# A change to a kernel

A Trainium2 kernel in raw Bass. Each change is traced through the code before it is run; then its result is given, and at the end why.

## The inputs

The reference program's inputs, by name, type and shape:

~~~text
x: float32 [384, 1024]
src: int32 [6528]
dst: int32 [6528]
edge_type_5: int32 [6528]
L0_gnn_edge_type_weights: float32 [4]
L0_gnn_wq: float32 [1024, 1024]
L0_gnn_bq: float32 [1024]
L0_gnn_wk: float32 [1024, 1024]
L0_gnn_bk: float32 [1024]
L0_gnn_wv: float32 [1024, 1024]
L0_gnn_bv: float32 [1024]
L0_gnn_wiq: float32 [1024, 1024]
L0_gnn_biq: float32 [1024]
L0_gnn_wik: float32 [1024, 1024]
L0_gnn_bik: float32 [1024]
L0_gnn_wiv: float32 [1024, 1024]
L0_gnn_biv: float32 [1024]
L0_gnn_wo: float32 [1024, 1024]
L0_gnn_bo: float32 [1024]
~~~

## The kernel

This version passes the check below. Parts that the changes do not touch are left out, as marked.

~~~python
from contextlib import ExitStack
import numpy as np
import concourse.bass as bass
from concourse import mybir
F32 = mybir.dt.float32
F32R = mybir.dt.float32r
F16 = mybir.dt.float16
BF16 = mybir.dt.bfloat16
I32 = mybir.dt.int32
ALU = mybir.AluOpType
ACT = mybir.ActivationFunctionType
P = 128
N = 384
F = 1024
H = 16
D = F // H
NT = N // P
KT = F // P
PAIRS = H // 2
E = 6528
ET = E // P
EG = 4
GROUPS = -(-ET // EG)
DST_ROW = 64
NW = 3 + 3 + 1
SLABS = NW * KT
HALF = 512
GS = F // HALF
KS = KT // GS
RAW = 3
RING = 4
AHEAD = RING - 1
HOTS = 2 * EG
EPS = 1e-5
LOW = -3.0e38
SCALE = 1.0 / float(np.sqrt(D))
EXP0 = 24
assert SCALE == 0.125 and H * D == F and ET * P == E and EXP0 + 4 * ET < 254
V0, VV0, Q0, K0, QK0, O0 = 0, KT, 2 * KT, 3 * KT, 4 * KT, 6 * KT
BQ, BK, BV, BIQ, BIK, BIV = (n * KT for n in range(6))
UNITS_FIRST = 2
UNITS_OF_SLAB = [2, 1, 1, 2, 1, 1, 2, 1]
assert UNITS_FIRST + sum(UNITS_OF_SLAB) == GROUPS
def tiles_of(group):
    return range(group * EG, min((group + 1) * EG, ET))
def gat_kernel(nc, slabs, x, edge_cols, edge_rows, edge_weights, biases, bo, out):
    with ExitStack() as ctx:
        def sb(name, shape, dt):
            return ctx.enter_context(nc.sbuf_tensor(name, shape, dt))
        def sem(name):
            return ctx.enter_context(nc.semaphore(name))
        x_sb = sb("x_sb", [P, NT, F], F32)
        a_hi = sb("a_hi", [P, KT, N], F32R)
        a_lo = sb("a_lo", [P, KT, N], F32R)
        b_hi = sb("b_hi", [P, KT, N], F32R)
        b_lo = sb("b_lo", [P, KT, N], F32R)
        c_hi = sb("c_hi", [P, KT, N], F32R)
        c_lo = sb("c_lo", [P, KT, N], F32R)
        v2 = sb("v2", [P, NT, PAIRS, 4, D], F32R)
        raw = sb("raw", [P, RAW, F], F32)
        w_hi = sb("w_hi", [P, RING, F], F32R)
        w_lo = sb("w_lo", [P, RING, F], F32R)
        qk_hi = sb("qk_hi", [P, 2, 2, N], F32R)
        qk_lo = sb("qk_lo", [P, 2, 2, N], F32R)
        work = sb("work", [P, NT * N + N], F32)
        prob = sb("prob", [P, 2, NT, N], F32)
        pt_hi = sb("pt_hi", [P, NT, N], F32R)
        pt_lo = sb("pt_lo", [P, NT, N], F32R)
        head_out = sb("head_out", [P, N], F32)
        bo_sb = sb("bo_sb", [P, F], F32)
        bias = sb("bias", [P, 6 * KT], F32)
        cols_i = sb("cols_i", [P, 3, ET], I32)
        cols = sb("cols", [P, 2, ET], F32)
        rows_i = sb("rows_i", [P, P], I32)
# ... lines 75 to 81 left out
        type3 = sb("type3", [P, ET], I32)
        cls_e = sb("cls_e", [P, ET], I32)
        tile_expo = sb("tile_expo", [P, ET], F32)
        hot_dst = sb("hot_dst", [P, HOTS, N], BF16)
        iota = sb("iota", [P, N], F16)
        select = sb("select", [P, ET], F16)
        above = sb("above", [P, P], F16)
        ident = sb("ident", [P, P], F32)
        ew = sb("ew", [P, 4], F32)
        sp = sb("sp", [P, 5, 4], F32)
        stats = sb("stats", [P, NT, 2, 6], F32)
        mean_var = sb("mean_var", [P, NT, 2], F32)
        var_eps = sb("var_eps", [P, NT], F32)
        minus_half = sb("minus_half", [P, NT], F32)
        rstd = sb("rstd", [P, NT], F32)
        shift = sb("shift", [P, NT], F32)
        row_max = sb("row_max", [P, 2, NT], F32)
        neg_max = sb("neg_max", [P, 2, NT], F32)
        row_sum = sb("row_sum", [P, 2, NT], F32)
        row_inv = sb("row_inv", [P, 2, NT], F32)
        y = x_sb
        assert HOTS * N * 2 == (NT + 1) * N * 4
        hot_src = work[:, :].bitcast(BF16).rearrange("p (r n) -> p r n", n=N)
        mask = work[:, 0:NT * N].rearrange("p (t n) -> p t n", n=N)
        half_sum = work[:, NT * N:(NT + 1) * N]
        diag = prob[:, 0]
        pick = prob
        winner = x_sb[:, 0:2, :].rearrange("p a b -> p (a b)")[:, 0:NT * N].rearrange("p (t n) -> p t n", n=N)
        cls = x_sb[:, 1:3, :].rearrange("p a b -> p (a b)")[:, 2 * F - NT * N:].bitcast(I32).rearrange("p (t n) -> p t n", n=N)
        bank = [ctx.enter_context(nc.psum_tensor(f"bank{i}", [P, HALF], F32)) for i in range(8)]
        mask_bank = bank[0:3]
        key_bank = bank[6:8]
        h_bank = bank[3:6]
        tile_bank = bank[3:5]
        v2_bank = [bank[5:8], bank[0:3]]
        score_bank = bank[0:3]
        pt_bank = bank[5:8]
        pair_bank = bank[3]
        head_bank = bank[4]
        out_bank = [bank[0:3], bank[5:8]]
        edges_in, small_in, bo_in, y_in = sem("edges_in"), sem("small_in"), sem("bo_in"), sem("y_in")
        x_in = [sem(f"x_in{t}") for t in range(NT)]
        slab_in = [sem(f"slab_in{r}") for r in range(RAW)]
        const_step, iota_ok, select_ok, above_ok = sem("const_step"), sem("iota_ok"), sem("select_ok"), sem("above_ok")
# ... lines 126 to 130 left out
        sp_step, sp_in, sp_exp, sp_ln, sp_ok = sem("sp_step"), sem("sp_in"), sem("sp_exp"), sem("sp_ln"), sem("sp_ok")
        mask_step, mask_ok = sem("mask_step"), sem("mask_ok")
        stats_step, stats_agg, var_ok, rstd_ok, shift_ok, h_ok = (
            sem("stats_step"), sem("stats_agg"), sem("var_ok"), sem("rstd_ok"), sem("shift_ok"), sem("h_ok"))
        h_turned, h_hi, h_lo = sem("h_turned"), sem("h_hi"), sem("h_lo")
        slab_hi, slab_lo, slab_used = sem("slab_hi"), sem("slab_lo"), sem("slab_used")
        tile_hi, tile_lo = sem("tile_hi"), sem("tile_lo")
        v2_done, v2_hi, v2_lo = sem("v2_done"), sem("v2_hi"), sem("v2_lo")
        score_done, masked, neg_max_ok = sem("score_done"), sem("masked"), sem("neg_max_ok")
        exp_done, inv_ok, prob_ok = sem("exp_done"), sem("inv_ok"), sem("prob_ok")
        pt_done, pt_hi_ok, pt_lo_ok = sem("pt_done"), sem("pt_hi_ok"), sem("pt_lo_ok")
        head_done, half_ok, head_sum, head_hi, head_lo = (
            sem("head_done"), sem("half_ok"), sem("head_sum"), sem("head_hi"), sem("head_lo"))
        y_ok, out_done, out_ok, stored = sem("y_ok"), sem("out_done"), sem("out_ok"), sem("stored")
        block = ctx.enter_context(nc.Block())
        def tile_place(t):
            stage, j = t // KT, t % KT
            if stage < 3:
                hi, lo, b = [(b_hi, b_lo, BV), (b_hi, b_lo, BQ), (c_hi, c_lo, BK)][stage]
                return hi[:, j, :], lo[:, j, :], b + j, tile_bank[t % 2]
            pair, which = (t - 3 * KT) // 2, t % 2
            return (qk_hi[:, pair % 2, which, :], qk_lo[:, pair % 2, which, :],
                    (BIQ, BIK)[which] + pair, pair_bank)
        def slab_of(t):
            return t if t < KT else t + KT
        def rows_of(h):
            own = (h % 2) * D
            return slice(own, own + D), slice(D - own, 2 * D - own)
        @block.sync
        def _(sp_eng):
            for t in range(NT):
                sp_eng.dma_start(x_sb[:, t, :], x[t * P:(t + 1) * P, :]).then_inc(x_in[t], 16)
            for s in range(SLABS):
                if s >= RAW:
                    sp_eng.wait_ge(slab_hi, s - RAW + 1)
                    sp_eng.wait_ge(slab_lo, s - RAW + 1)
                sp_eng.dma_start(raw[:, s % RAW, :], slabs[s]).then_inc(slab_in[s % RAW], 16)
                if s == VV0 + RAW:
                    sp_eng.wait_ge(h_turned, KT)
                    sp_eng.wait_ge(mask_ok, 1)
                    for t in range(NT):
                        sp_eng.dma_start(y[:, t, :], x[t * P:(t + 1) * P, :]).then_inc(y_in, 16)
            for g in range(GS):
                for t in range(NT):
                    sp_eng.wait_ge(out_ok, g * NT + t + 1)
                    sp_eng.dma_start(out[t * P:(t + 1) * P, g * HALF:(g + 1) * HALF],
# ... lines 177 to 179 left out
        def _(pool):
# ... lines 181 to 200 left out
                nc.gpsimd.affine_select(out=diag[:, t, :], in_=diag[:, t, :], compare_op=ALU.not_equal,
                                        fill=2.0 ** (EXP0 - 1 - 127), base=t * P, pattern=[[-1, N]],
                                        channel_multiplier=1).then_inc(diag_ok, 1)
            pool.wait_ge(var_ok, 1)
            nc.gpsimd.tensor_tensor(rstd[:], var_eps[:], minus_half[:], ALU.pow).then_inc(rstd_ok, 1)
            def split_lo(s):
                pool.wait_ge(slab_hi, s + 1)
                if s >= RING:
                    pool.wait_ge(slab_used, s - RING + 1)
                nc.gpsimd.tensor_tensor(w_lo[:, s % RING, :], raw[:, s % RAW, :],
                                        w_hi[:, s % RING, :].bitcast(F32), ALU.subtract).then_inc(slab_lo, 1)
            def pair_lo_part(pair):
                pool.wait_ge(head_hi, pair + 1)
                nc.gpsimd.tensor_tensor(a_lo[:, pair, :], head_out[:], a_hi[:, pair, :].bitcast(F32),
                                        ALU.subtract).then_inc(head_lo, 1)
            for s in range(QK0 + 2 + AHEAD):
                split_lo(s)
                if s == Q0 + AHEAD:
                    pool.wait_ge(y_in, 16 * NT)
                    pool.wait_ge(bo_in, 16)
                    for t in range(NT):
                        nc.gpsimd.tensor_tensor(y[:, t, :], y[:, t, :], bo_sb[:], ALU.add).then_inc(y_ok, 1)
            for i in range(H + 1):
                s = QK0 + 2 + AHEAD + i
                if s < O0 + RING:
                    split_lo(s)
                if i >= 3 and i % 2 == 1:
                    pair_lo_part((i - 3) // 2)
                if i < H:
                    pool.wait_ge(inv_ok, i + 1)
                    for t in range(NT):
                        nc.gpsimd.tensor_scalar(prob[:, i % 2, t, :], prob[:, i % 2, t, :],
                                                row_inv[:, i % 2, t:t + 1], 1.0, ALU.mult,
                                                ALU.mult).then_inc(prob_ok, 1)
            pair_lo_part(PAIRS - 1)
            for s in range(O0 + RING, SLABS):
                split_lo(s)
        @block.scalar
        def _(act):
            act.dma_start(cols_i[:], edge_cols).then_inc(edges_in, 16)
            act.dma_start(rows_i[:], edge_rows).then_inc(edges_in, 16)
            act.dma_start(ew[:], edge_weights.rearrange("(a n) -> a n", a=1).to_broadcast([P, 4])).then_inc(small_in, 16)
            act.dma_start(bias[:], biases).then_inc(small_in, 16)
            act.dma_start(bo_sb[:], bo.rearrange("(a n) -> a n", a=1).to_broadcast([P, F])).then_inc(bo_in, 16)
            act.wait_ge(sp_in, 1)
            nc.scalar.activation(sp[:, 2, :], sp[:, 1, :], ACT.Exp).then_inc(sp_exp, 1)
            act.wait_ge(sp_exp, 1)
            nc.scalar.activation(sp[:, 3, :], sp[:, 2, :], ACT.Ln, bias=1.0).then_inc(sp_ln, 1)
            act.wait_ge(shift_ok, 1)
            for t in range(NT):
                nc.scalar.activation(x_sb[:, t, :], x_sb[:, t, :], ACT.Relu, scale=rstd[:, t:t + 1],
                                     bias=shift[:, t:t + 1]).then_inc(h_ok, 1)
            def split_hi(s):
                act.wait_ge(slab_in[s % RAW], 16 * (s // RAW + 1))
                if s >= RING:
                    act.wait_ge(slab_used, s - RING + 1)
                nc.scalar.activation(w_hi[:, s % RING, :], raw[:, s % RAW, :], ACT.Copy).then_inc(slab_hi, 1)
            def tile_hi_part(t):
                hi, _, b, psum = tile_place(t)
                act.wait_ge(slab_used, slab_of(t) + 1)
                nc.scalar.activation(hi, psum[:, 0:N], ACT.Identity, bias=bias[:, b:b + 1]).then_inc(tile_hi, 1)
            split_hi(0)
            for k in range(KT):
                act.wait_ge(h_turned, k + 1)
                nc.scalar.activation(a_hi[:, k, :], h_bank[k % 3][:, 0:N], ACT.Copy).then_inc(h_hi, 1)
            for s in range(1, AHEAD):
                split_hi(s)
            act.wait_ge(small_in, 32)
            for s in range(QK0 + 2):
                split_hi(s + AHEAD)
                if s < VV0:
                    tile_hi_part(s)
                elif s < Q0:
                    g, k = (s - VV0) // KS, (s - VV0) % KS
                    if k == KS - 1:
                        for t in range(NT):
# ... lines 277 to 286 left out
                    tile_hi_part(s - KT)
            def pair_hi_part(pair):
                act.wait_ge(head_sum, 2 * pair + 2)
                nc.scalar.activation(a_hi[:, pair, :], head_out[:], ACT.Copy).then_inc(head_hi, 1)
            for i in range(H + 1):
                if i >= 3 and i % 2 == 1:
                    pair_hi_part((i - 3) // 2)
# ... lines 294 to 300 left out
                        nc.scalar.activation(prob[:, i % 2, t, :], prob[:, i % 2, t, :], ACT.Exp, scale=SCALE,
                                             bias=neg_max[:, i % 2, t:t + 1],
                                             accum_out=row_sum[:, i % 2, t:t + 1]).then_inc(exp_done, 1)
                if QK0 + 2 + AHEAD + i < O0 + RING:
                    split_hi(QK0 + 2 + AHEAD + i)
                if i < 2 * PAIRS - 2:
                    tile_hi_part(3 * KT + 2 + i)
                if i >= 1:
                    own, other = rows_of(i - 1)
                    act.wait_ge(head_done, i)
                    b = BIV + (i - 1) // 2
                    nc.scalar.activation(half_sum[own, :], head_bank[other, 0:N], ACT.Identity,
                                         bias=bias[own, b:b + 1]).then_inc(half_ok, 1)
            pair_hi_part(PAIRS - 1)
            for s in range(O0 + RING, SLABS):
                split_hi(s)
        @block.vector
        def _(dve):
            dve.wait_ge(edges_in, 32)
# ... lines 320 to 326 left out
            dve.wait_ge(tile_expo_ok, 1)
            dve.wait_ge(edge_step, 4)
            nc.vector.tensor_tensor(expo[:], cls_e[:], tile_expo[:], ALU.add).then_inc(edge_step, 1)
            for t in range(NT):
                dve.wait_ge(x_in[t], 16)
                for b in range(2):
                    nc.vector.bn_stats(stats[:, t, b, :], x_sb[:, t, b * HALF:(b + 1) * HALF]).then_inc(stats_step, 1)
                dve.wait_ge(stats_step, 2 * (t + 1))
                nc.vector.bn_aggr(mean_var[:, t, :], stats[:, t, :, :]).then_inc(stats_agg, 1)
            dve.wait_ge(stats_agg, NT)
            nc.vector.tensor_scalar(var_eps[:], mean_var[:, :, 1], EPS, None, ALU.add).then_inc(var_ok, 1)
            dve.wait_ge(small_in, 32)
            nc.vector.tensor_scalar(sp[:, 0, :], ew[:], -1.0, None, ALU.mult).then_inc(sp_step, 1)
            dve.wait_ge(sp_step, 1)
            nc.vector.tensor_tensor(sp[:, 1, :], sp[:, 0, :], ew[:], ALU.min).then_inc(sp_in, 1)
            nc.vector.tensor_scalar(sp[:, 4, :], ew[:], 0.0, None, ALU.max).then_inc(sp_step, 1)
            dve.wait_ge(rstd_ok, 1)
            nc.vector.scalar_tensor_tensor(shift[:], mean_var[:, :, 0], -1.0, rstd[:],
                                           op0=ALU.mult, op1=ALU.mult).then_inc(shift_ok, 1)
            dve.wait_ge(sp_ln, 1)
            dve.wait_ge(sp_step, 2)
            nc.vector.tensor_tensor(sp[:, 0, :], sp[:, 3, :], sp[:, 4, :], ALU.add).then_inc(sp_step, 1)
            dve.wait_ge(sp_step, 3)
            nc.vector.tensor_scalar(sp[:, 1, :], sp[:, 0, :], 1.0 / SCALE, None, ALU.mult).then_inc(sp_ok, 1)
            def edge_unit(g):
                tiles = tiles_of(g)
                dve.wait_ge(keys_done, g + 1)
# ... lines 354 to 377 left out
                                            ALU.mult).then_inc(hot_ok, 1)
            def tile_lo_part(t):
                hi, lo, b, psum = tile_place(t)
                dve.wait_ge(tile_hi, t + 1)
                nc.vector.scalar_tensor_tensor(lo, psum[:, 0:N], bias[:, b:b + 1], hi.bitcast(F32),
                                               op0=ALU.add, op1=ALU.subtract).then_inc(tile_lo, 1)
            def build_mask():
                dve.wait_ge(hot_used, ET)
                dve.wait_ge(diag_ok, NT)
# ... lines 387 to 405 left out
                nc.vector.tensor_tensor(a_lo[:, k, :], h_bank[k % 3][:, 0:N], a_hi[:, k, :].bitcast(F32),
                                        ALU.subtract).then_inc(h_lo, 1)
            unit = UNITS_FIRST
            for s in range(QK0 + 2):
                if s < VV0:
                    for _ in range(UNITS_OF_SLAB[s]):
                        edge_unit(unit)
                        unit += 1
                    tile_lo_part(s)
                    if s == VV0 - 1:
                        build_mask()
                elif s < Q0:
                    g, k = (s - VV0) // KS, (s - VV0) % KS
# ... lines 419 to 427 left out
            for i in range(H + 1):
# ... lines 429 to 443 left out
                        nc.vector.tensor_tensor(pt_lo[:, m, :], pt_bank[m][:, 0:N], pt_hi[:, m, :].bitcast(F32),
                                                ALU.subtract).then_inc(pt_lo_ok, 1)
                if i < H:
                    dve.wait_ge(exp_done, (i + 1) * NT)
                    nc.vector.reciprocal(row_inv[:, i % 2, :], row_sum[:, i % 2, :]).then_inc(inv_ok, 1)
                if i < 2 * PAIRS - 2:
                    tile_lo_part(3 * KT + 2 + i)
                if i >= 1:
                    own, _ = rows_of(i - 1)
                    dve.wait_ge(half_ok, i)
                    if i >= 3:
                        dve.wait_ge(head_lo, (i - 1) // 2)
                    nc.vector.tensor_tensor(head_out[own, :], head_bank[own, 0:N], half_sum[own, :],
                                            ALU.add).then_inc(head_sum, 1)
            for g in range(GS):
                for t in range(NT):
                    if t < NT - 1:
                        dve.wait_ge(out_done, g * (NT - 1) + t + 1)
                    else:
                        dve.wait_ge(slab_used, O0 + (g + 1) * KS)
                    if g == t == 0:
                        dve.wait_ge(y_ok, NT)
                    part = slice(g * HALF, (g + 1) * HALF)
                    nc.vector.tensor_tensor(y[:, t, part], out_bank[g][t][:, :], y[:, t, part],
                                            ALU.add).then_inc(out_ok, 1)
        @block.tensor
        def _(pe):
            def products(psum, w, a, first, last):
                nc.tensor.matmul(psum, w[0], a[0], start=first, stop=False)
                nc.tensor.matmul(psum, w[0], a[1], start=False, stop=False)
                return nc.tensor.matmul(psum, w[1], a[0], start=False, stop=last)
            def keys(g):
                for t in tiles_of(g):
                    mm = nc.tensor.matmul(key_bank[g % 2][:, (t % EG) * P:(t % EG + 1) * P],
                                          select[:, t:t + 1].to_broadcast([P, P]), rows[:], start=True, stop=True)
                mm.then_inc(keys_done, 1)
# ... lines 480 to 487 left out
                    pe.wait_ge(later_ok, tiles_of(g)[-1] + 1)
                    keys(g + 2)
            def split_slab(s):
                pe.wait_ge(slab_hi, s + 1)
                pe.wait_ge(slab_lo, s + 1)
                return w_hi[:, s % RING, :], w_lo[:, s % RING, :]
            def tile(t, a_h, a_l):
                hi, lo = split_slab(slab_of(t))
                if t >= 3 * KT:
                    pe.wait_ge(tile_lo, t)
                elif t >= 2:
                    pe.wait_ge(tile_lo, t - 1)
                psum = tile_place(t)[3]
                for k in range(KT):
                    c = slice(k * P, (k + 1) * P)
                    mm = products(psum[:, 0:N], (hi[:, c], lo[:, c]), (a_h[:, k, :], a_l[:, k, :]), k == 0, k == KT - 1)
                mm.then_inc(slab_used, 1)
            def moving(s, base, a_h, a_l, banks, done):
# ... lines 506 to 518 left out
            pe.wait_ge(select_ok, 1)
            keys(0)
            keys(1)
            for g in range(UNITS_FIRST):
                edge_unit(g)
            pe.wait_ge(h_ok, NT)
            pe.wait_ge(ident_ok, 1)
            for k in range(KT):
                if k >= 3:
                    pe.wait_ge(h_lo, k - 2)
                for t in range(NT):
                    mm = nc.tensor.transpose(h_bank[k % 3][:, t * P:(t + 1) * P], x_sb[:, t, k * P:(k + 1) * P], ident[:])
                mm.then_inc(h_turned, 1)
            pe.wait_ge(h_lo, KT)
            unit = UNITS_FIRST
            for t in range(KT):
                tile(t, a_hi, a_lo)
# ... lines 536 to 546 left out
            def pair_tile(t):
                if t % 2 == 0:
                    tile(t, b_hi, b_lo)
                else:
                    tile(t, c_hi, c_lo)
            def scores(h):
                own, _ = rows_of(h)
                turn = h // 2 % 2
                if h % 2 == 0:
                    pe.wait_ge(tile_lo, 3 * KT + h + 2)
                for n in range(NT):
                    if h >= 1:
                        pe.wait_ge(masked, (h - 1) * NT + n + 1)
                    m = slice(n * P, (n + 1) * P)
                    products(score_bank[n][:, 0:N], (qk_hi[own, turn, 0, m], qk_lo[own, turn, 0, m]),
                             (qk_hi[own, turn, 1, :], qk_lo[own, turn, 1, :]), True, True).then_inc(score_done, 1)
            def turn_probs(h):
                pe.wait_ge(prob_ok, (h + 1) * NT)
                for m in range(NT):
# ... lines 566 to 571 left out
            def heads_values(h):
                pair = h // 2
                if h >= 1:
                    pe.wait_ge(head_sum, h)
                for m in range(NT):
                    pe.wait_ge(pt_lo_ok, h * NT + m + 1)
                    w = v2[:, m, pair, 2 * (h % 2):2 * (h % 2) + 2, :]
                    nc.tensor.matmul(head_bank[:, 0:N], w, pt_hi[:, m, :], start=(m == 0), stop=False)
                    mm = nc.tensor.matmul(head_bank[:, 0:N], w, pt_lo[:, m, :], start=False, stop=(m == NT - 1))
                mm.then_inc(head_done, 1)
            pe.wait_ge(v2_lo, GS * NT)
            pair_tile(3 * KT)
            pair_tile(3 * KT + 1)
            for i in range(H + 1):
                if i < H:
                    scores(i)
                if i >= 1:
                    turn_probs(i - 1)
                if i < H - 2:
                    pair_tile(3 * KT + 2 + i)
                if i >= 1:
                    heads_values(i - 1)
            for s in range(O0, SLABS):
                if s < O0 + KS:
                    pe.wait_ge(head_lo, GS * (s - O0 + 1))
                moving(s, O0, a_hi, a_lo, out_bank, out_done)
def kernel(x, src, dst, edge_type_5, L0_gnn_edge_type_weights, L0_gnn_wq, L0_gnn_bq, L0_gnn_wk, L0_gnn_bk,
           L0_gnn_wv, L0_gnn_bv, L0_gnn_wiq, L0_gnn_biq, L0_gnn_wik, L0_gnn_bik, L0_gnn_wiv, L0_gnn_biv,
           L0_gnn_wo, L0_gnn_bo):
# ... lines 601 to 612 left out
    biases = np.concatenate([np.asarray(b).reshape(KT, P) for b in (
        L0_gnn_bq, L0_gnn_bk, L0_gnn_bv, L0_gnn_biq, L0_gnn_bik, L0_gnn_biv)]).T
# ... lines 615 to 621 left out
    args = [nc.dram_tensor(name, a.shape, mybir.dt.from_np(a.dtype), kind="ExternalInput").ap()
            for name, a in arrays.items()]
    out = nc.dram_tensor("out_y", (N, F), F32, kind="ExternalOutput").ap()
# ... lines 625 to 627 left out
~~~

## The check

Each version is built for the chip and then run in the instruction-level simulator with its race detector on. The run must end, and the outputs must be finite and agree with the reference within bounds. A version can fail by a data race, a semaphore race, a deadlock, NaN or inf, wrong values, a read of memory that it has not written, or a refusal by the build. The simulator fills memory that was never written with NaN and refuses most reads of bytes that still belong to an earlier tile.

## Change 1, to the kernel above

~~~diff
--- before.py
+++ after.py
@@ -38,8 +38,9 @@
 assert SCALE == 0.125 and H * D == F and ET * P == E and EXP0 + 4 * ET < 254
 V0, VV0, Q0, K0, QK0, O0 = 0, KT, 2 * KT, 3 * KT, 4 * KT, 6 * KT
 BQ, BK, BV, BIQ, BIK, BIV = (n * KT for n in range(6))
-UNITS_FIRST = 2
-UNITS_OF_SLAB = [2, 1, 1, 2, 1, 1, 2, 1]
+UNITS_FIRST = 1
+UNITS_OF_SLAB = [2, 1, 2, 1, 2, 1, 2, 1]
+TILES_AHEAD = 3
 assert UNITS_FIRST + sum(UNITS_OF_SLAB) == GROUPS
 def tiles_of(group):
     return range(group * EG, min((group + 1) * EG, ET))
@@ -60,14 +61,14 @@
         raw = sb("raw", [P, RAW, F], F32)
         w_hi = sb("w_hi", [P, RING, F], F32R)
         w_lo = sb("w_lo", [P, RING, F], F32R)
-        qk_hi = sb("qk_hi", [P, 2, 2, N], F32R)
-        qk_lo = sb("qk_lo", [P, 2, 2, N], F32R)
+        q2 = sb("q2", [P, 2, 2, N], F32R)
+        k2_hi = sb("k2_hi", [P, 2, 2, N], F32R)
+        k2_lo = sb("k2_lo", [P, 2, 2, N], F32R)
         work = sb("work", [P, NT * N + N], F32)
         prob = sb("prob", [P, 2, NT, N], F32)
         pt_hi = sb("pt_hi", [P, NT, N], F32R)
         pt_lo = sb("pt_lo", [P, NT, N], F32R)
-        head_out = sb("head_out", [P, N], F32)
-        bo_sb = sb("bo_sb", [P, F], F32)
+        work2 = sb("work2", [P, NT * N + N], F32)
         bias = sb("bias", [P, 6 * KT], F32)
         cols_i = sb("cols_i", [P, 3, ET], I32)
         cols = sb("cols", [P, 2, ET], F32)
@@ -82,7 +83,6 @@
         type3 = sb("type3", [P, ET], I32)
         cls_e = sb("cls_e", [P, ET], I32)
         tile_expo = sb("tile_expo", [P, ET], F32)
-        hot_dst = sb("hot_dst", [P, HOTS, N], BF16)
         iota = sb("iota", [P, N], F16)
         select = sb("select", [P, ET], F16)
         above = sb("above", [P, P], F16)
@@ -104,6 +104,9 @@
         hot_src = work[:, :].bitcast(BF16).rearrange("p (r n) -> p r n", n=N)
         mask = work[:, 0:NT * N].rearrange("p (t n) -> p t n", n=N)
         half_sum = work[:, NT * N:(NT + 1) * N]
+        hot_dst = work2[:, :].bitcast(BF16).rearrange("p (r n) -> p r n", n=N)
+        bo_sb = work2[:, 0:F]
+        head_out = work2[:, F:F + N]
         diag = prob[:, 0]
         pick = prob
         winner = x_sb[:, 0:2, :].rearrange("p a b -> p (a b)")[:, 0:NT * N].rearrange("p (t n) -> p t n", n=N)
@@ -111,15 +114,15 @@
         bank = [ctx.enter_context(nc.psum_tensor(f"bank{i}", [P, HALF], F32)) for i in range(8)]
         mask_bank = bank[0:3]
         key_bank = bank[6:8]
-        h_bank = bank[3:6]
+        h_bank = [bank[5], bank[4], bank[3]]
         tile_bank = bank[3:5]
         v2_bank = [bank[5:8], bank[0:3]]
         score_bank = bank[0:3]
         pt_bank = bank[5:8]
         pair_bank = bank[3]
         head_bank = bank[4]
-        out_bank = [bank[0:3], bank[5:8]]
-        edges_in, small_in, bo_in, y_in = sem("edges_in"), sem("small_in"), sem("bo_in"), sem("y_in")
+        out_bank = [[bank[3], bank[0], bank[1]], [bank[2], bank[5], bank[6]]]
+        edges_in, small_in, y_in = sem("edges_in"), sem("small_in"), sem("y_in")
         x_in = [sem(f"x_in{t}") for t in range(NT)]
         slab_in = [sem(f"slab_in{r}") for r in range(RAW)]
         const_step, iota_ok, select_ok, above_ok = sem("const_step"), sem("iota_ok"), sem("select_ok"), sem("above_ok")
@@ -134,7 +137,7 @@
             sem("stats_step"), sem("stats_agg"), sem("var_ok"), sem("rstd_ok"), sem("shift_ok"), sem("h_ok"))
         h_turned, h_hi, h_lo = sem("h_turned"), sem("h_hi"), sem("h_lo")
         slab_hi, slab_lo, slab_used = sem("slab_hi"), sem("slab_lo"), sem("slab_used")
-        tile_hi, tile_lo = sem("tile_hi"), sem("tile_lo")
+        tile_hi, tile_lo, k2_step = sem("tile_hi"), sem("tile_lo"), sem("k2_step")
         v2_done, v2_hi, v2_lo = sem("v2_done"), sem("v2_hi"), sem("v2_lo")
         score_done, masked, neg_max_ok = sem("score_done"), sem("masked"), sem("neg_max_ok")
         exp_done, inv_ok, prob_ok = sem("exp_done"), sem("inv_ok"), sem("prob_ok")
@@ -149,8 +152,21 @@
                 hi, lo, b = [(b_hi, b_lo, BV), (b_hi, b_lo, BQ), (c_hi, c_lo, BK)][stage]
                 return hi[:, j, :], lo[:, j, :], b + j, tile_bank[t % 2]
             pair, which = (t - 3 * KT) // 2, t % 2
-            return (qk_hi[:, pair % 2, which, :], qk_lo[:, pair % 2, which, :],
-                    (BIQ, BIK)[which] + pair, pair_bank)
+            return None, None, (BIQ, BIK)[which] + pair, bank[4] if t - 3 * KT in (1, 3) else pair_bank
+        def tile_hi_count(t):
+            return t + 1 + max(0, t + 1 - 3 * KT)
+        def split_place(s):
+            j = s - O0 - KS
+            if j < 0:
+                return w_hi[:, s % RING, :], w_lo[:, s % RING, :]
+            hi, lo = (b_hi, b_lo) if j < 3 else (c_hi, c_lo)
+            part = slice(j % 3 * F, (j % 3 + 1) * F)
+            return tuple(a[:, :, :].rearrange("p k n -> p (k n)")[:, part] for a in (hi, lo))
+        def wait_split_place(eng, s):
+            if s >= O0 + KS:
+                eng.wait_ge(slab_used, O0)
+            elif s >= RING:
+                eng.wait_ge(slab_used, s - RING + 1)
         def slab_of(t):
             return t if t < KT else t + KT
         def rows_of(h):
@@ -158,18 +174,23 @@
             return slice(own, own + D), slice(D - own, 2 * D - own)
         @block.sync
         def _(sp_eng):
+            sp_eng.dma_start(rows_i[:], edge_rows).then_inc(edges_in, 16)
+            sp_eng.dma_start(cols_i[:], edge_cols).then_inc(edges_in, 16)
             for t in range(NT):
                 sp_eng.dma_start(x_sb[:, t, :], x[t * P:(t + 1) * P, :]).then_inc(x_in[t], 16)
             for s in range(SLABS):
                 if s >= RAW:
-                    sp_eng.wait_ge(slab_hi, s - RAW + 1)
                     sp_eng.wait_ge(slab_lo, s - RAW + 1)
                 sp_eng.dma_start(raw[:, s % RAW, :], slabs[s]).then_inc(slab_in[s % RAW], 16)
-                if s == VV0 + RAW:
+                if s == 0:
+                    sp_eng.dma_start(bias[:], biases).then_inc(small_in, 16)
+                    sp_eng.dma_start(ew[:], edge_weights.rearrange("(a n) -> a n", a=1).to_broadcast([P, 4])).then_inc(small_in, 16)
+                if s == Q0 + 2:
                     sp_eng.wait_ge(h_turned, KT)
                     sp_eng.wait_ge(mask_ok, 1)
                     for t in range(NT):
                         sp_eng.dma_start(y[:, t, :], x[t * P:(t + 1) * P, :]).then_inc(y_in, 16)
+                    sp_eng.dma_start(bo_sb, bo.rearrange("(a n) -> a n", a=1).to_broadcast([P, F])).then_inc(y_in, 16)
             for g in range(GS):
                 for t in range(NT):
                     sp_eng.wait_ge(out_ok, g * NT + t + 1)
@@ -201,75 +222,74 @@
                 nc.gpsimd.affine_select(out=diag[:, t, :], in_=diag[:, t, :], compare_op=ALU.not_equal,
                                         fill=2.0 ** (EXP0 - 1 - 127), base=t * P, pattern=[[-1, N]],
                                         channel_multiplier=1).then_inc(diag_ok, 1)
-            pool.wait_ge(var_ok, 1)
-            nc.gpsimd.tensor_tensor(rstd[:], var_eps[:], minus_half[:], ALU.pow).then_inc(rstd_ok, 1)
+            for t in range(NT):
+                pool.wait_ge(var_ok, t + 1)
+                nc.gpsimd.tensor_tensor(rstd[:, t:t + 1], var_eps[:, t:t + 1], minus_half[:, 0:1],
+                                        ALU.pow).then_inc(rstd_ok, 1)
             def split_lo(s):
                 pool.wait_ge(slab_hi, s + 1)
-                if s >= RING:
-                    pool.wait_ge(slab_used, s - RING + 1)
-                nc.gpsimd.tensor_tensor(w_lo[:, s % RING, :], raw[:, s % RAW, :],
-                                        w_hi[:, s % RING, :].bitcast(F32), ALU.subtract).then_inc(slab_lo, 1)
+                hi, lo = split_place(s)
+                nc.gpsimd.tensor_tensor(lo, raw[:, s % RAW, :], hi.bitcast(F32), ALU.subtract).then_inc(slab_lo, 1)
             def pair_lo_part(pair):
                 pool.wait_ge(head_hi, pair + 1)
-                nc.gpsimd.tensor_tensor(a_lo[:, pair, :], head_out[:], a_hi[:, pair, :].bitcast(F32),
+                nc.gpsimd.tensor_tensor(a_lo[:, pair, :], head_out, a_hi[:, pair, :].bitcast(F32),
                                         ALU.subtract).then_inc(head_lo, 1)
-            for s in range(QK0 + 2 + AHEAD):
+            for s in range(QK0 + TILES_AHEAD + AHEAD):
                 split_lo(s)
-                if s == Q0 + AHEAD:
-                    pool.wait_ge(y_in, 16 * NT)
-                    pool.wait_ge(bo_in, 16)
+                if s == Q0 + 2 * AHEAD:
+                    pool.wait_ge(y_in, 16 * (NT + 1))
                     for t in range(NT):
-                        nc.gpsimd.tensor_tensor(y[:, t, :], y[:, t, :], bo_sb[:], ALU.add).then_inc(y_ok, 1)
+                        nc.gpsimd.tensor_tensor(y[:, t, :], y[:, t, :], bo_sb, ALU.add).then_inc(y_ok, 1)
             for i in range(H + 1):
-                s = QK0 + 2 + AHEAD + i
-                if s < O0 + RING:
-                    split_lo(s)
                 if i >= 3 and i % 2 == 1:
                     pair_lo_part((i - 3) // 2)
                 if i < H:
-                    pool.wait_ge(inv_ok, i + 1)
                     for t in range(NT):
+                        pool.wait_ge(inv_ok, i * NT + t + 1)
                         nc.gpsimd.tensor_scalar(prob[:, i % 2, t, :], prob[:, i % 2, t, :],
                                                 row_inv[:, i % 2, t:t + 1], 1.0, ALU.mult,
                                                 ALU.mult).then_inc(prob_ok, 1)
+                split_lo(QK0 + TILES_AHEAD + AHEAD + i)
             pair_lo_part(PAIRS - 1)
-            for s in range(O0 + RING, SLABS):
-                split_lo(s)
+            split_lo(SLABS - 1)
         @block.scalar
         def _(act):
-            act.dma_start(cols_i[:], edge_cols).then_inc(edges_in, 16)
-            act.dma_start(rows_i[:], edge_rows).then_inc(edges_in, 16)
-            act.dma_start(ew[:], edge_weights.rearrange("(a n) -> a n", a=1).to_broadcast([P, 4])).then_inc(small_in, 16)
-            act.dma_start(bias[:], biases).then_inc(small_in, 16)
-            act.dma_start(bo_sb[:], bo.rearrange("(a n) -> a n", a=1).to_broadcast([P, F])).then_inc(bo_in, 16)
-            act.wait_ge(sp_in, 1)
-            nc.scalar.activation(sp[:, 2, :], sp[:, 1, :], ACT.Exp).then_inc(sp_exp, 1)
-            act.wait_ge(sp_exp, 1)
-            nc.scalar.activation(sp[:, 3, :], sp[:, 2, :], ACT.Ln, bias=1.0).then_inc(sp_ln, 1)
-            act.wait_ge(shift_ok, 1)
-            for t in range(NT):
-                nc.scalar.activation(x_sb[:, t, :], x_sb[:, t, :], ACT.Relu, scale=rstd[:, t:t + 1],
-                                     bias=shift[:, t:t + 1]).then_inc(h_ok, 1)
             def split_hi(s):
                 act.wait_ge(slab_in[s % RAW], 16 * (s // RAW + 1))
-                if s >= RING:
-                    act.wait_ge(slab_used, s - RING + 1)
-                nc.scalar.activation(w_hi[:, s % RING, :], raw[:, s % RAW, :], ACT.Copy).then_inc(slab_hi, 1)
+                wait_split_place(act, s)
+                nc.scalar.activation(split_place(s)[0], raw[:, s % RAW, :], ACT.Copy).then_inc(slab_hi, 1)
             def tile_hi_part(t):
                 hi, _, b, psum = tile_place(t)
                 act.wait_ge(slab_used, slab_of(t) + 1)
-                nc.scalar.activation(hi, psum[:, 0:N], ACT.Identity, bias=bias[:, b:b + 1]).then_inc(tile_hi, 1)
-            split_hi(0)
+                if t < 3 * KT:
+                    nc.scalar.activation(hi, psum[:, 0:N], ACT.Identity, bias=bias[:, b:b + 1]).then_inc(tile_hi, 1)
+                    return
+                turn, dst = (t - 3 * KT) // 2 % 2, (q2, k2_hi)[t % 2]
+                for h in range(2):
+                    own, _ = rows_of(h)
+                    nc.scalar.activation(dst[own, turn, h, :], psum[own, 0:N], ACT.Identity,
+                                         bias=bias[own, b:b + 1]).then_inc(tile_hi, 1)
+            for t in range(NT):
+                if t == NT - 1:
+                    split_hi(0)
+                act.wait_ge(shift_ok, t + 1)
+                nc.scalar.activation(x_sb[:, t, :], x_sb[:, t, :], ACT.Relu, scale=rstd[:, t:t + 1],
+                                     bias=shift[:, t:t + 1]).then_inc(h_ok, 1)
             for k in range(KT):
                 act.wait_ge(h_turned, k + 1)
                 nc.scalar.activation(a_hi[:, k, :], h_bank[k % 3][:, 0:N], ACT.Copy).then_inc(h_hi, 1)
             for s in range(1, AHEAD):
                 split_hi(s)
             act.wait_ge(small_in, 32)
-            for s in range(QK0 + 2):
+            for s in range(QK0 + TILES_AHEAD):
                 split_hi(s + AHEAD)
                 if s < VV0:
                     tile_hi_part(s)
+                    if s == 2:
+                        act.wait_ge(sp_in, 1)
+                        nc.scalar.activation(sp[:, 2, :], sp[:, 1, :], ACT.Exp).then_inc(sp_exp, 1)
+                        act.wait_ge(sp_exp, 1)
+                        nc.scalar.activation(sp[:, 3, :], sp[:, 2, :], ACT.Ln, bias=1.0).then_inc(sp_ln, 1)
                 elif s < Q0:
                     g, k = (s - VV0) // KS, (s - VV0) % KS
                     if k == KS - 1:
@@ -287,7 +307,7 @@
                     tile_hi_part(s - KT)
             def pair_hi_part(pair):
                 act.wait_ge(head_sum, 2 * pair + 2)
-                nc.scalar.activation(a_hi[:, pair, :], head_out[:], ACT.Copy).then_inc(head_hi, 1)
+                nc.scalar.activation(a_hi[:, pair, :], head_out, ACT.Copy).then_inc(head_hi, 1)
             for i in range(H + 1):
                 if i >= 3 and i % 2 == 1:
                     pair_hi_part((i - 3) // 2)
@@ -301,10 +321,9 @@
                         nc.scalar.activation(prob[:, i % 2, t, :], prob[:, i % 2, t, :], ACT.Exp, scale=SCALE,
                                              bias=neg_max[:, i % 2, t:t + 1],
                                              accum_out=row_sum[:, i % 2, t:t + 1]).then_inc(exp_done, 1)
-                if QK0 + 2 + AHEAD + i < O0 + RING:
-                    split_hi(QK0 + 2 + AHEAD + i)
-                if i < 2 * PAIRS - 2:
-                    tile_hi_part(3 * KT + 2 + i)
+                split_hi(QK0 + TILES_AHEAD + AHEAD + i)
+                if i < H - TILES_AHEAD:
+                    tile_hi_part(3 * KT + TILES_AHEAD + i)
                 if i >= 1:
                     own, other = rows_of(i - 1)
                     act.wait_ge(head_done, i)
@@ -312,8 +331,7 @@
                     nc.scalar.activation(half_sum[own, :], head_bank[other, 0:N], ACT.Identity,
                                          bias=bias[own, b:b + 1]).then_inc(half_ok, 1)
             pair_hi_part(PAIRS - 1)
-            for s in range(O0 + RING, SLABS):
-                split_hi(s)
+            split_hi(SLABS - 1)
         @block.vector
         def _(dve):
             dve.wait_ge(edges_in, 32)
@@ -327,27 +345,33 @@
             dve.wait_ge(tile_expo_ok, 1)
             dve.wait_ge(edge_step, 4)
             nc.vector.tensor_tensor(expo[:], cls_e[:], tile_expo[:], ALU.add).then_inc(edge_step, 1)
+            def shift_part(t):
+                dve.wait_ge(rstd_ok, t + 1)
+                nc.vector.scalar_tensor_tensor(shift[:, t:t + 1], mean_var[:, t, 0:1], -1.0, rstd[:, t:t + 1],
+                                               op0=ALU.mult, op1=ALU.mult).then_inc(shift_ok, 1)
             for t in range(NT):
                 dve.wait_ge(x_in[t], 16)
                 for b in range(2):
                     nc.vector.bn_stats(stats[:, t, b, :], x_sb[:, t, b * HALF:(b + 1) * HALF]).then_inc(stats_step, 1)
                 dve.wait_ge(stats_step, 2 * (t + 1))
                 nc.vector.bn_aggr(mean_var[:, t, :], stats[:, t, :, :]).then_inc(stats_agg, 1)
-            dve.wait_ge(stats_agg, NT)
-            nc.vector.tensor_scalar(var_eps[:], mean_var[:, :, 1], EPS, None, ALU.add).then_inc(var_ok, 1)
-            dve.wait_ge(small_in, 32)
-            nc.vector.tensor_scalar(sp[:, 0, :], ew[:], -1.0, None, ALU.mult).then_inc(sp_step, 1)
-            dve.wait_ge(sp_step, 1)
-            nc.vector.tensor_tensor(sp[:, 1, :], sp[:, 0, :], ew[:], ALU.min).then_inc(sp_in, 1)
-            nc.vector.tensor_scalar(sp[:, 4, :], ew[:], 0.0, None, ALU.max).then_inc(sp_step, 1)
-            dve.wait_ge(rstd_ok, 1)
-            nc.vector.scalar_tensor_tensor(shift[:], mean_var[:, :, 0], -1.0, rstd[:],
-                                           op0=ALU.mult, op1=ALU.mult).then_inc(shift_ok, 1)
-            dve.wait_ge(sp_ln, 1)
-            dve.wait_ge(sp_step, 2)
-            nc.vector.tensor_tensor(sp[:, 0, :], sp[:, 3, :], sp[:, 4, :], ALU.add).then_inc(sp_step, 1)
-            dve.wait_ge(sp_step, 3)
-            nc.vector.tensor_scalar(sp[:, 1, :], sp[:, 0, :], 1.0 / SCALE, None, ALU.mult).then_inc(sp_ok, 1)
+                dve.wait_ge(stats_agg, t + 1)
+                nc.vector.tensor_scalar(var_eps[:, t:t + 1], mean_var[:, t, 1:2], EPS, None, ALU.add).then_inc(var_ok, 1)
+                if t >= 1:
+                    shift_part(t - 1)
+            shift_part(NT - 1)
+            def softplus_in():
+                dve.wait_ge(small_in, 32)
+                nc.vector.tensor_scalar(sp[:, 0, :], ew[:], -1.0, None, ALU.mult).then_inc(sp_step, 1)
+                nc.vector.tensor_scalar(sp[:, 4, :], ew[:], 0.0, None, ALU.max).then_inc(sp_step, 1)
+                dve.wait_ge(sp_step, 1)
+                nc.vector.tensor_tensor(sp[:, 1, :], sp[:, 0, :], ew[:], ALU.min).then_inc(sp_in, 1)
+            def softplus_out():
+                dve.wait_ge(sp_ln, 1)
+                dve.wait_ge(sp_step, 2)
+                nc.vector.tensor_tensor(sp[:, 0, :], sp[:, 3, :], sp[:, 4, :], ALU.add).then_inc(sp_step, 1)
+                dve.wait_ge(sp_step, 3)
+                nc.vector.tensor_scalar(sp[:, 1, :], sp[:, 0, :], 1.0 / SCALE, None, ALU.mult).then_inc(sp_ok, 1)
             def edge_unit(g):
                 tiles = tiles_of(g)
                 dve.wait_ge(keys_done, g + 1)
@@ -378,9 +402,29 @@
                                             ALU.mult).then_inc(hot_ok, 1)
             def tile_lo_part(t):
                 hi, lo, b, psum = tile_place(t)
-                dve.wait_ge(tile_hi, t + 1)
-                nc.vector.scalar_tensor_tensor(lo, psum[:, 0:N], bias[:, b:b + 1], hi.bitcast(F32),
-                                               op0=ALU.add, op1=ALU.subtract).then_inc(tile_lo, 1)
+                if t < 3 * KT:
+                    dve.wait_ge(tile_hi, t + 1)
+                    nc.vector.scalar_tensor_tensor(lo, psum[:, 0:N], bias[:, b:b + 1], hi.bitcast(F32),
+                                                   op0=ALU.add, op1=ALU.subtract).then_inc(tile_lo, 1)
+                    return
+                pair, is_k = (t - 3 * KT) // 2, t % 2
+                turn = pair % 2
+                for h in range(2):
+                    own, other = rows_of(h)
+                    dve.wait_ge(tile_hi, tile_hi_count(t) - 1 + h)
+                    hi = (q2, k2_hi)[is_k][own, turn, h, :].bitcast(F32)
+                    lo = k2_lo[own, turn, h, :] if is_k else q2[other, turn, h, :]
+                    last = nc.vector.scalar_tensor_tensor(lo, psum[own, 0:N], bias[own, b:b + 1], hi, op0=ALU.add,
+                                                          op1=ALU.subtract)
+                    if is_k:
+                        last.then_inc(k2_step, 1)
+                        nc.vector.tensor_copy(k2_hi[other, turn, h, :], hi)
+                if is_k:
+                    for h in range(2):
+                        own, other = rows_of(h)
+                        dve.wait_ge(k2_step, 2 * pair + h + 1)
+                        last = nc.vector.tensor_copy(k2_lo[other, turn, h, :], k2_lo[own, turn, h, :].bitcast(F32))
+                last.then_inc(tile_lo, 1)
             def build_mask():
                 dve.wait_ge(hot_used, ET)
                 dve.wait_ge(diag_ok, NT)
@@ -406,12 +450,16 @@
                 nc.vector.tensor_tensor(a_lo[:, k, :], h_bank[k % 3][:, 0:N], a_hi[:, k, :].bitcast(F32),
                                         ALU.subtract).then_inc(h_lo, 1)
             unit = UNITS_FIRST
-            for s in range(QK0 + 2):
+            for s in range(QK0 + TILES_AHEAD):
                 if s < VV0:
                     for _ in range(UNITS_OF_SLAB[s]):
                         edge_unit(unit)
                         unit += 1
                     tile_lo_part(s)
+                    if s == 1:
+                        softplus_in()
+                    if s == 4:
+                        softplus_out()
                     if s == VV0 - 1:
                         build_mask()
                 elif s < Q0:
@@ -444,10 +492,11 @@
                         nc.vector.tensor_tensor(pt_lo[:, m, :], pt_bank[m][:, 0:N], pt_hi[:, m, :].bitcast(F32),
                                                 ALU.subtract).then_inc(pt_lo_ok, 1)
                 if i < H:
-                    dve.wait_ge(exp_done, (i + 1) * NT)
-                    nc.vector.reciprocal(row_inv[:, i % 2, :], row_sum[:, i % 2, :]).then_inc(inv_ok, 1)
-                if i < 2 * PAIRS - 2:
-                    tile_lo_part(3 * KT + 2 + i)
+                    for t in range(NT):
+                        dve.wait_ge(exp_done, i * NT + t + 1)
+                        nc.vector.reciprocal(row_inv[:, i % 2, t:t + 1], row_sum[:, i % 2, t:t + 1]).then_inc(inv_ok, 1)
+                if i < H - TILES_AHEAD:
+                    tile_lo_part(3 * KT + TILES_AHEAD + i)
                 if i >= 1:
                     own, _ = rows_of(i - 1)
                     dve.wait_ge(half_ok, i)
@@ -455,14 +504,10 @@
                         dve.wait_ge(head_lo, (i - 1) // 2)
                     nc.vector.tensor_tensor(head_out[own, :], head_bank[own, 0:N], half_sum[own, :],
                                             ALU.add).then_inc(head_sum, 1)
+            dve.wait_ge(y_ok, NT)
             for g in range(GS):
                 for t in range(NT):
-                    if t < NT - 1:
-                        dve.wait_ge(out_done, g * (NT - 1) + t + 1)
-                    else:
-                        dve.wait_ge(slab_used, O0 + (g + 1) * KS)
-                    if g == t == 0:
-                        dve.wait_ge(y_ok, NT)
+                    dve.wait_ge(out_done, g * NT + t + 1)
                     part = slice(g * HALF, (g + 1) * HALF)
                     nc.vector.tensor_tensor(y[:, t, part], out_bank[g][t][:, :], y[:, t, part],
                                             ALU.add).then_inc(out_ok, 1)
@@ -488,17 +533,18 @@
                     pe.wait_ge(later_ok, tiles_of(g)[-1] + 1)
                     keys(g + 2)
             def split_slab(s):
-                pe.wait_ge(slab_hi, s + 1)
                 pe.wait_ge(slab_lo, s + 1)
-                return w_hi[:, s % RING, :], w_lo[:, s % RING, :]
+                return split_place(s)
             def tile(t, a_h, a_l):
                 hi, lo = split_slab(slab_of(t))
-                if t >= 3 * KT:
+                if t >= 3 * KT + 4:
                     pe.wait_ge(tile_lo, t)
                 elif t >= 2:
                     pe.wait_ge(tile_lo, t - 1)
                 psum = tile_place(t)[3]
                 for k in range(KT):
+                    if t == 0:
+                        pe.wait_ge(h_lo, max(k + 1, KT - 2))
                     c = slice(k * P, (k + 1) * P)
                     mm = products(psum[:, 0:N], (hi[:, c], lo[:, c]), (a_h[:, k, :], a_l[:, k, :]), k == 0, k == KT - 1)
                 mm.then_inc(slab_used, 1)
@@ -519,17 +565,17 @@
             pe.wait_ge(select_ok, 1)
             keys(0)
             keys(1)
-            for g in range(UNITS_FIRST):
-                edge_unit(g)
             pe.wait_ge(h_ok, NT)
             pe.wait_ge(ident_ok, 1)
             for k in range(KT):
+                if k == 3:
+                    for g in range(UNITS_FIRST):
+                        edge_unit(g)
                 if k >= 3:
                     pe.wait_ge(h_lo, k - 2)
                 for t in range(NT):
                     mm = nc.tensor.transpose(h_bank[k % 3][:, t * P:(t + 1) * P], x_sb[:, t, k * P:(k + 1) * P], ident[:])
                 mm.then_inc(h_turned, 1)
-            pe.wait_ge(h_lo, KT)
             unit = UNITS_FIRST
             for t in range(KT):
                 tile(t, a_hi, a_lo)
@@ -550,7 +596,6 @@
                 else:
                     tile(t, c_hi, c_lo)
             def scores(h):
-                own, _ = rows_of(h)
                 turn = h // 2 % 2
                 if h % 2 == 0:
                     pe.wait_ge(tile_lo, 3 * KT + h + 2)
@@ -558,8 +603,10 @@
                     if h >= 1:
                         pe.wait_ge(masked, (h - 1) * NT + n + 1)
                     m = slice(n * P, (n + 1) * P)
-                    products(score_bank[n][:, 0:N], (qk_hi[own, turn, 0, m], qk_lo[own, turn, 0, m]),
-                             (qk_hi[own, turn, 1, :], qk_lo[own, turn, 1, :]), True, True).then_inc(score_done, 1)
+                    nc.tensor.matmul(score_bank[n][:, 0:N], q2[:, turn, h % 2, m], k2_hi[:, turn, h % 2, :],
+                                     start=True, stop=False)
+                    nc.tensor.matmul(score_bank[n][:, 0:N], q2[:, turn, h % 2, m], k2_lo[:, turn, h % 2, :],
+                                     start=False, stop=True).then_inc(score_done, 1)
             def turn_probs(h):
                 pe.wait_ge(prob_ok, (h + 1) * NT)
                 for m in range(NT):
@@ -573,28 +620,56 @@
                 pair = h // 2
                 if h >= 1:
                     pe.wait_ge(head_sum, h)
+                else:
+                    pe.wait_ge(tile_lo, 3 * KT + 4)
                 for m in range(NT):
                     pe.wait_ge(pt_lo_ok, h * NT + m + 1)
                     w = v2[:, m, pair, 2 * (h % 2):2 * (h % 2) + 2, :]
                     nc.tensor.matmul(head_bank[:, 0:N], w, pt_hi[:, m, :], start=(m == 0), stop=False)
                     mm = nc.tensor.matmul(head_bank[:, 0:N], w, pt_lo[:, m, :], start=False, stop=(m == NT - 1))
                 mm.then_inc(head_done, 1)
+            def out_part(g, n, ks):
+                m = slice(n * P, (n + 1) * P)
+                for k in ks:
+                    s, b = O0 + g * KS + k // GS, k % GS
+                    pe.wait_ge(head_lo, k + 1)
+                    hi, lo = split_slab(s)
+                    c = slice(b * HALF, (b + 1) * HALF)
+                    mm = products(out_bank[g][n][:, :], (a_hi[:, k, m], a_lo[:, k, m]), (hi[:, c], lo[:, c]),
+                                  k == 0, k == KT - 1)
+                if k == KT - 1:
+                    mm.then_inc(out_done, 1)
             pe.wait_ge(v2_lo, GS * NT)
-            pair_tile(3 * KT)
-            pair_tile(3 * KT + 1)
+            for t in range(TILES_AHEAD):
+                pair_tile(3 * KT + t)
             for i in range(H + 1):
                 if i < H:
                     scores(i)
+                if i == H:
+                    out_part(0, 2, range(0, KT - 2))
                 if i >= 1:
                     turn_probs(i - 1)
-                if i < H - 2:
-                    pair_tile(3 * KT + 2 + i)
+                if i < H - TILES_AHEAD:
+                    pair_tile(3 * KT + TILES_AHEAD + i)
+                elif i == H - 3:
+                    pe.wait_ge(tile_lo, 5 * KT)
+                    out_part(0, 0, range(0, 4))
+                elif i == H - 2:
+                    out_part(0, 0, range(4, KT - 2))
+                elif i == H - 1:
+                    pe.wait_ge(masked, H * NT)
+                    out_part(0, 1, range(0, KT - 2))
+                else:
+                    for n in range(NT):
+                        out_part(0, n, [KT - 2])
                 if i >= 1:
                     heads_values(i - 1)
-            for s in range(O0, SLABS):
-                if s < O0 + KS:
-                    pe.wait_ge(head_lo, GS * (s - O0 + 1))
-                moving(s, O0, a_hi, a_lo, out_bank, out_done)
+            out_part(1, 0, range(0, KT - 1))
+            for n in range(NT):
+                out_part(0, n, [KT - 1])
+            out_part(1, 0, [KT - 1])
+            out_part(1, 1, range(KT))
+            out_part(1, 2, range(KT))
 def kernel(x, src, dst, edge_type_5, L0_gnn_edge_type_weights, L0_gnn_wq, L0_gnn_bq, L0_gnn_wk, L0_gnn_bk,
            L0_gnn_wv, L0_gnn_bv, L0_gnn_wiq, L0_gnn_biq, L0_gnn_wik, L0_gnn_bik, L0_gnn_wiv, L0_gnn_biv,
            L0_gnn_wo, L0_gnn_bo):
~~~

### Trace

1. Hunks in order.
   - Constants: `UNITS_FIRST = 1`, a new `UNITS_OF_SLAB`, `TILES_AHEAD = 3`.
   - Buffers: `qk_*` become `q2`, `k2_hi`, `k2_lo`. `work2` holds `hot_dst`, `bo_sb` and `head_out`.
   - PSUM: `h_bank` is reversed, `out_bank` is remapped.
   - Semaphores: `bo_in` goes and `k2_step` comes.
   - Helpers: `tile_place`, `tile_hi_count`, `split_place`, `wait_split_place`.
   - Sync: more DMAs, one wait fewer.
   - Pool: rstd per tile, split waits removed, `split_lo` moved.
   - ACT: tile parts in halves, Exp/Ln moved.
   - DVE: statistics per tile, softplus moved, `tile_lo_part` in halves, reciprocal per tile.
   - PE: h_lo waits, edge unit moved, two-matmul scores, `out_part`.

2. Space. Removed: 12288 (qk) + 1536 + 4096 + 6144 = 24064 bytes. Added: 18432 + 6144 = 24576. Growth is 512 bytes. The printed tensors sum to about 209182 against about 208 KiB. The declarations in lines 75 to 81 are left out, so the total cannot be formed; only hidden sizes between roughly 3298 and 3810 bytes would make these 512 decisive.

3. `work2` aliasing. It has 1536 words: `hot_dst` uses 8*384*2 = 6144 bytes (all), `bo_sb` words 0..1023, `head_out` 1024..1407. Does the bo DMA overwrite live one-hots? Sync waits `mask_ok` first, and `build_mask` begins with `dve.wait_ge(hot_used, ET)`, so the PE reads are over. `head_out` comes later on DVE. `y_in` now counts four DMAs and the only wait is 64, the full count.

4. Units: 1 + 12 = 13 = GROUPS. PE runs transposes k=0..2, then edge unit 0, then needs `h_lo` 1. Could this lock? Keys 0 and 1 are already issued, so DVE's unit 0 does not need the later transposes. In slab 0 DVE does units 1 and 2; keys(2) come from PE unit 0. Slab 1 takes unit 3, slab 2 units 4 and 5, each with keys from a PE unit at least two back. Parts of both `edge_unit` bodies are left out; the printed lines show no cycle.

5. Transposes: k=5 is in bank 3, k=6 in bank 5, k=7 in bank 4. Tile 0 writes bank 3 after `h_lo >= 6`, so k=5 has been read. k=6 waits 7, k=7 waits 8. Tile 1 writes bank 4 after 8. Both hazards are covered.

6. Statistics. `shift_part(t-1)` reads `mean_var` after `stats_agg` was waited, and `rstd` after `rstd_ok`. ACT rewrites x tile t only after `shift_ok` t+1, later than `bn_stats`. DVE reads `bias` at tile 0 without its own `small_in` wait now; `tile_hi` >= 1 comes from ACT after `act.wait_ge(small_in, 32)`. `softplus_in` at DVE s=1 feeds ACT s=2, and its result returns at DVE s=4: no cycle. `sp_step >= 1` has two pending increments, both from in-order DVE, the first being the needed one.

7. Removed split waits. Pool waits `slab_hi` s+1, and ACT incremented that after its `slab_used` wait. Sync and PE wait `slab_lo`, which follows `slab_hi`. The order is transitive throughout. In head iteration i the slab is 38+i: i=0 needs `slab_used` 35, given by tile 26 (slab 34), issued before the loop; i=13, slab 51, needs 48, given by tile 39 at PE i=12; i=16 is slab 54, then 55.

8. Slabs 52..55 go to b (j=0..2) and c (j=3), 1024 words each out of 3072. Are b and c still read? `slab_used` reaches 40 tiles + 8 V slabs = 48 = O0 only after tile 39. ACT waits it, and pool follows by `slab_hi`. `moving` is partly left out, but its slabs are already counted by `slab_of`.

9. Pair tile banks. 24 in bank 3 waits `tile_lo` 23 (tile 22 read); 25 in bank 4 waits 24; 26 in 3 waits 25; 27 in 4 waits 26; 28 in 3 waits 28; 29 waits 29. Head values also use bank 4: `heads_values(0)` waits `3 * KT + 4` = 28, so tile 27 is read.

10. Counts: tile 24 gives waits 25 and 26, tile 25 gives 27 and 28, tile 39 gives 55 and 56. ACT's total is 24 + 32 = 56. `k2_step` for pair p is waited at 2p+1 and 2p+2 before its copies, so the DVE read-after-write has its wait.

11. Buffer turns. Tile 28 writes turn 0 at i=1, after PE issued scores(1), the last reader of pair 0. In general tile 2p runs at i=2p-3 after scores(2p-3). The lead of three is exactly enough. `scores(2)` needs 28 and tile 27 was issued at i=0.

12. Arithmetic. For h=0, q2 rows 0..63 are q hi and 64..127 q lo; for h=1 they are swapped. `k2_hi` and `k2_lo` carry the same values on both halves. The two matmuls give (qhi+qlo)·khi and (qhi+qlo)·klo, the complete product. All halves are written: ACT own, DVE other, `k2_lo` own and other. The unincremented `k2_hi` copies precede the `tile_lo` increment on DVE, a strict FIFO.

13. Can DVE's h=0 read collide with ACT's h=1 read? They share the bank but use partitions 0..63 and 64..127. The Trainium skill's PSUM page says collisions are per bank and 32-partition quadrant, with different quadrants measured clean. The DVE operands start on one quadrant; only the output is displaced.

14. Output. Bank 3 opens at i=13 after `tile_lo` 40. Bank 0 opens at i=15 after `masked` 48, bank 1 at i=16, bank 2 afterwards. Banks 5 and 6 follow `heads_values(15)`, which waited `pt_lo_ok` 48. Each output bank has one start at k=0, and no other group starts there meanwhile.

15. Output waits. k=5 at i=14 needs `head_lo` 6: pool i=13, from `head_sum` 12 at DVE i=12. k=6 at i=16 needs 7, from `head_sum` 14. After the loop, slab 55 needs ACT past `pair_hi_part(7)`, whose `head_sum` 16 comes from `heads_values(15)`, already issued. Increments of `out_done` run (0,0),(0,1),(0,2),(1,0),(1,1),(1,2), matching `g * NT + t + 1`.

16. Softmax. `inv_ok` now rises three per head and pool waits i*3+t+1. ACT lines 294 to 300 and DVE lines 429 to 443 are left out; nothing printed contradicts the new count.

17. Weighing. No fault was found in the printed lines. The riskiest access is the overlapping half reads of one PSUM bank in the pair tiles, closed by `psum[own, 0:N]` lying in separate quadrants. Next is slab 52's write over b, closed by `eng.wait_ge(slab_used, O0)`. The remaining risks are the hidden space total and the left-out lines. A pass is forecast.

Verdict before the run: it passes the check (chance of passing: 83 in 100).

### Result

The version passed the check.

## Why change 1 passed

A near version failed with a data race:

~~~text
PsumBankConflict: PSUM bank conflict (core 0): Activation READ(bank3) and the earlier PE WRITE(bank3) both use PSUM bank 3, partitions 0-31, and nothing orders them: the earlier instruction is PE instruction #52 and engine Activation is only synchronized with PE instructions through #45.
Prior Instruction I-2023 :  PE Matmult wait:S[h_lo]>=2 out=[dt.float32@bank3_set:[[512, 128], [1, 384]]] in=[dt.float32r@a_hi_set+384:[[3072, 128], [1, 384]], dt.float32r@w_hi_set+128:[[4096, 128], [1, 128]]] start_tensor_calc=False stop_tensor_calc=False tile_size=(128, 128) tile_position=(0, 0) 
[cut]
~~~

From that version to this one:

~~~diff
--- before.py
+++ after.py
@@ -115,5 +115,5 @@
         mask_bank = bank[0:3]
         key_bank = bank[6:8]
-        h_bank = bank[3:6]
+        h_bank = [bank[5], bank[4], bank[3]]
         tile_bank = bank[3:5]
         v2_bank = [bank[5:8], bank[0:3]]
@@ -545,5 +545,5 @@
                 for k in range(KT):
                     if t == 0:
-                        pe.wait_ge(h_lo, k + 1)
+                        pe.wait_ge(h_lo, max(k + 1, KT - 2))
                     c = slice(k * P, (k + 1) * P)
                     mm = products(psum[:, 0:N], (hi[:, c], lo[:, c]), (a_h[:, k, :], a_l[:, k, :]), k == 0, k == KT - 1)
~~~

The place most likely to break is PE's early start of tile 0. The change removes `pe.wait_ge(h_lo, KT)`, while `tile_bank` still gives tile 0 bank 3, which the transposes also use. With `h_bank = [bank[5], bank[4], bank[3]]`, bank 3 holds k=2 and k=5. The first wait, `max(k + 1, KT - 2)`, is `h_lo` >= 6, and the sixth increment marks k=5 as split. DVE's `a_lo` subtraction reads ACT's `a_hi`, so ACT's read of the bank is likely covered too (the `h_hi` wait is left out). k=7, in bank 4, is covered by tile 0's last wait, 8, before tile 1 starts.

The near version had `bank[3:6]`, so k=6 was in bank 3, and PE waited only `k + 1`. Its message names a PE matmul into bank 3 with `h_lo` >= 2, tile 0's k=1, against an ACT read of bank 3 that nothing orders. That read is the copy of k=6: the k=3 turn is already split, because the transposes of k=6 wait for `h_lo` >= 4. Both edits matter: the old order would need 7, and the new order with `k + 1` would start tile 0 with only 5 assured, from the wait before the k=7 transposes, where 6 is needed (neither run alone). The rule comes from the message and the PSUM page: two engines on one bank and quadrant must be ordered.

On a chip. No chip run of this version is shown, and a pass in the simulator leaves that open.

The trace in hindsight. The forecast was right. Step 5 decided it: k=5 in bank 3 is closed by 6, through the lines where the near version differs; k=7 in bank 4, closed by 8, is the same in both. Step 17 ranked the half reads of the pair tiles as riskiest, yet the demonstrated failure lay at step 5's place. Step 2 has a false range: 209182 is the sum after the change, so the hidden sizes that would make the 512 bytes decisive lie roughly between 3650 and 4160 bytes, not between 3298 and 3810. Steps 2, 4, 8 and 16 leaned partly on left-out lines, as did the ACT side of step 5. The pass settles that the build finds room for the extra 512 bytes, that the edge units do not lock, and that the checker accepts the half reads and the `inv_ok` counts.

To carry over. When a full wait before a PSUM bank's reuse is split into per-step waits, list which late producer step last used each bank, and check that the first wait before the new write counts past that step's readers.
